# A change to a kernel

A Trainium2 kernel in raw Bass. Each change is traced through the code before it is run; then its result is given, and at the end why.

## The inputs

From the reference program:

~~~python
kernel_name = 'mk_xattn_ffn_d1_seqx_r4_ad2f57'
~~~

The reference program's inputs, by name, type and shape:

~~~text
x: float32 [4, 512, 512]
ctx_2048: float32 [4, 512, 512]
L0_xattn_Wq: float32 [512, 512]
L0_xattn_bq: float32 [512]
L0_xattn_Wkv: float32 [512, 1024]
L0_xattn_bkv: float32 [1024]
L0_xattn_Wp: float32 [512, 512]
L0_xattn_bp: float32 [512]
L0_ffn_router_w: float32 [32, 512]
L0_ffn_expert_bias: float32 [32]
L0_ffn_gate_w: float32 [32, 256, 512]
L0_ffn_up_w: float32 [32, 256, 512]
L0_ffn_down_w: float32 [32, 512, 256]
L0_ffn_shared_gate_w: float32 [256, 512]
L0_ffn_shared_up_w: float32 [256, 512]
L0_ffn_shared_down_w: float32 [512, 256]
~~~

## The kernel

This version passes the check below. Parts that the changes do not touch are left out, as marked.

~~~python
import math
from contextlib import ExitStack
import concourse.bass as bass
from concourse import mybir
F32 = mybir.dt.float32
BF16 = mybir.dt.bfloat16
F16 = mybir.dt.float16
I32 = mybir.dt.int32
U32 = mybir.dt.uint32
I8 = mybir.dt.int8
U8 = mybir.dt.uint8
U16 = mybir.dt.uint16
# ... lines 13 to 15 left out
P = 128
ROUND = 1.5 * 2.0 ** 23
def attention_and_experts(nc, x, ctx_in, wq, wkv, wp, biases, bv, router, ebias, moe_w, out):
    T, D = x.shape
    TK = ctx_in.shape[0]
    DC = D // P
    HD = 32
    H = D // HD
    TT = T // P
    KT = TK // P
    GK = KT // DC
    E = router.shape[1] // DC
    I = D // 2
    TOP = 4
    EW = moe_w.shape[2]
    HALF = TK // 2
    LAG = 7
    BEHIND = 3
    OUT_AT = (9, 10, 11, 13, 14)
    NS = 4
    SURE = T * TOP // P
    RT = SURE + E
    NT = RT + 8
# ... lines 39 to 46 stand in the diff
    LN255 = math.log(255.0)
# ... lines 48 to 53 stand in the diff
            return es.enter_context(nc.sbuf_tensor(name, shape, dt))
        psS = [es.enter_context(nc.psum_tensor(f"psS{c}", [P, HALF], F32)) for c in range(2)]
        psAV = [es.enter_context(nc.psum_tensor(f"psAV{c}", [P, D], F32)) for c in range(2)]
        psT = es.enter_context(nc.psum_tensor("psT", [P, D], F32))
        psP = es.enter_context(nc.psum_tensor("psP", [P, D], F32))
        ident = sb("ident", [P, P], F32)
# ... lines 60 to 62 left out
        logits = sb("logits", [P, TT, E], F32)
# ... lines 64 to 66 left out
        ebias_sb = sb("ebias_sb", [P, E], F32)
        count = sb("count", [P, P], F32)
        count_i = sb("count_i", [P, P], I32)
        count_h = sb("count_h", [P, P], F16)
        part = sb("part", [P, 1], F32)
        part_i = sb("part_i", [P, 1], I32)
        own_rows = sb("own_rows", [P, SHARED], I32)
        WORDS = 50900
        mem = sb("mem", [P, WORDS], F32)
        at = [0]
        def cut(words, dt=F32):
            a = mem[:, at[0]:at[0] + words]
            at[0] += words
            assert at[0] <= WORDS, at[0]
            return a if dt == F32 else a.bitcast(dt)
# ... lines 82 to 91 left out
        xt = cut(D)
# ... lines 93 to 105 left out
        Z = [cut(H) for _ in range(2)]
# ... lines 107 to 116 left out
        bias_rows = mem[0:1, bias_at + 3 * D:bias_at + 3 * 3 * D].bitcast(BF16)[:, 0:9 * D].rearrange(
            "p (r n) -> p r n", r=3)
# ... lines 119 to 124 stand in the diff
        kamax, ksc, krc = cut(H), cut(H), cut(H)
# ... lines 126 to 130 left out
        at[0] = phase_start
# ... lines 132 to 135 left out
        x1 = cut(D)
        xn2 = cut(D)
        at[0] = behind_keys
        p8 = [cut(TK // 4, U8) for _ in range(NS)]
# ... lines 140 to 146 stand in the diff
        xg = [cut(D + E) for _ in range(MU)]
        xT = [cut(D).rearrange("p (c t) -> p c t", c=DC) for _ in range(2)]
        gu = [cut(2 * I) for _ in range(2)]
        sg = [cut(I) for _ in range(2)]
        hid = [cut(I) for _ in range(2)]
        hT = [cut(I).rearrange("p (c t) -> p c t", c=I // P) for _ in range(2)]
# ... lines 153 to 155 left out
        absl, ex, u, lnu, inv, score, sel, full, prod, share = (
            cut(TT * E).rearrange("p (t e) -> p t e", t=TT) for _ in range(10))
        onehot = [cut(TT * E).rearrange("p (t e) -> p t e", t=TT) for _ in range(TOP)]
        maskb = cut(TT * E // 2, BF16)
        top8 = cut(TT * 8).rearrange("p (t k) -> p t k", t=TT)
        top8i = cut(TT * 8, U32).rearrange("p (t k) -> p t k", t=TT)
        topf = cut(TT * TOP).rearrange("p (t k) -> p t k", t=TT)
# ... lines 163 to 174 left out
        pad_of, token_id = cut(NT), cut(TT)
# ... lines 176 to 193 left out
                 for i in range(2)]
# ... lines 195 to 202 stand in the diff
        bankR = psAV[0][:]
        bankX = psAV[1][:]
        bankL = psAV[0][:, 0:NT]
        def sem(name):
            return es.enter_context(nc.semaphore(name))
# ... lines 208 to 211 left out
        av_done = sem("av_done")
# ... lines 213 to 223 left out
        gu_mm = sem("gu_mm")
        gu_ready = sem("gu_ready")
        hT_ready = sem("hT_ready")
        h_ready = sem("h_ready")
# ... lines 228 to 238 left out
        logits_cp = sem("logits_cp")
        passed = sem("passed")
        probs_ready = sem("probs_ready")
        q8_ready = sem("q8_ready")
# ... lines 243 to 250 left out
        r_abs = sem("r_abs")
        r_bias = sem("r_bias")
        r_chain = sem("r_chain")
        r_exp = sem("r_exp")
        r_iota = sem("r_iota")
        r_ln = sem("r_ln")
        r_mask = sem("r_mask")
        r_plus = sem("r_plus")
        r_soft = sem("r_soft")
        r_sqrt = sem("r_sqrt")
        router_ev = sem("router_ev")
# ... lines 262 to 264 left out
        silu_ready = sem("silu_ready")
        tokens_tr = sem("tokens_tr")
# ... lines 267 to 282 left out
        x1_ready = sem("x1_ready")
        x1_stored = sem("x1_stored")
        xT_ready = sem("xT_ready")
        x_again = sem("x_again")
        x_in = sem("x_in")
        xn2_ready = sem("xn2_ready")
        xn2_stored = sem("xn2_stored")
# ... lines 290 to 292 left out
        y_ready = sem("y_ready")
        s_top = sem("r_top")
# ... lines 295 to 299 left out
        share_ready = sem("share_ready")
        share_stored = sem("share_stored")
# ... lines 302 to 310 left out
        half_max = [sem(f"half_max_{i}") for i in range(2)]
# ... lines 312 to 319 left out
        own_in = [sem(f"own_in_{i}") for i in range(MU)]
        probs_moved = [sem(f"probs_moved_{i}") for i in range(NS)]
        queries_moved = [sem(f"queries_moved_{i}") for i in range(2)]
# ... lines 323 to 334 stand in the diff
# ... lines 335 to 404 left out
        def pe_step(pe, tt, l):
# ... lines 406 to 419 left out
            if not isinstance(n, int) or 0 <= n - LAG < TT * H:
                ho, slot, bank = (h - LAG) % H, (l - LAG) % NS, psAV[p if h >= LAG else 1 - p]
# ... lines 422 to 424 left out
# ... lines 425 to 430 stand in the diff
                last.then_inc(av_done, 1)
# ... lines 432 to 442 left out
            if h in OUT_AT:
                pe_finish(pe, t - 1, 1 + OUT_AT.index(h), psAV[1 - p])
            if h == 12:
# ... lines 446 to 457 stand in the diff
                act.wait_ge(q8_ready, t + 2)
                nc.scalar.activation(qst[:, :, 0:3, :], hv(q8).unsqueeze(2).to_broadcast([P, H, 3, HD]),
                                         ACT.Copy).then_inc(q_spread, 1)
# ... lines 461 to 467 left out
            if h == 15 and there(t - 2):
                if due(t - 1):
                    act.wait_ge(router_mm, t - 1)
                nc.scalar.activation(logits[:, t - 2, :] if isinstance(t, int)
                                         else logits[:, bass.ds(t - 2, 1), :].rearrange("p a e -> p (a e)"),
                                         psP[:, 0:E], ACT.Copy).then_inc(logits_cp, 1)
# ... lines 474 to 479 stand in the diff
                if due(t - 1):
                    act.wait_ge(attn_mm, t - 1)
                nc.scalar.activation(anT.rearrange("p c t -> p (c t)"), psT[:], ACT.Copy).then_inc(attn_ev, 1)
            if h == 13 and there(t - 1):
                if due(t):
                    act.wait_ge(attn_mm, t)
                if due(16 * (t - 1)):
# ... lines 487 to 492 stand in the diff
# ... lines 493 to 495 left out
                nc.scalar.activation(p8[slot], S[slot], ACT.Exp, bias=NB[:, slot:slot + 1],
                                         scale=sq[p][:, h:h + 1], accum_out=Z[p][:, h:h + 1]).then_inc(exp_done, 1)
# ... lines 498 to 588 left out
        def pool_step(pool, tt, l):
# ... lines 590 to 628 left out
            if h == 3 and there(t - 2):
# ... lines 630 to 634 left out
                if due(t - 2):
                    pool.wait_ge(xn2_stored, 16 * (t - 2))
                    apart(pool, t)
# ... lines 638 to 643 stand in the diff
            return ap[t * P:(t + 1) * P, :] if isinstance(t, int) else ap[bass.ds(t * P, P), :]
        def sp_ahead(sp, h):
            if h in SHARED_AT:
                piece = SHARED_AT.index(h)
# ... lines 648 to 651 left out
                sp.dma_start(shared_w[:, words], moe_w[E, :, words]).then_inc(shared_in, 16)
# ... lines 653 to 661 stand in the diff
            if h == 3 and there(t + 2):
                sp.wait_ge(query_tr, t + 2)
                apart(sp, t + 2)
                sp.dma_start(xn, rows(xn_dram, t + 2)).then_inc(xn_in, 16)
            if h == 2 and there(t - 1):
                if due(t - 1):
# ... lines 668 to 673 stand in the diff
                    apart(sp, t - 1)
                sp.dma_start(rows(xn2_dram, t - 2)[:, 0:D], xn2).then_inc(xn2_stored, 16)
# ... lines 676 to 702 left out
# ... lines 703 to 709 stand in the diff
                step(eng, TT // 2 - 1, l)
        def pool_constants(pool):
            nc.gpsimd.memset(onesb[:], 1.0).then_inc(r_iota, 1)
# ... lines 713 to 719 left out
            nc.gpsimd.tensor_copy(count[:], count_i[:]).then_inc(r_iota, 1)
            nc.gpsimd.tensor_copy(part[:], part_i[:]).then_inc(r_iota, 1)
            pool.wait_ge(r_iota, 7)
# ... lines 723 to 755 stand in the diff
            if due(k - 1):
                pe.wait_ge(y_ready, k - 1)
            for c in range(I // P):
                last = nc.tensor.matmul(bankY[o], hT[o][:, c, :], w(DC * 2 * I + c * D, D),
# ... lines 760 to 781 stand in the diff
        def dve_hid(dve, k, o):
# ... lines 783 to 827 stand in the diff
            nc.tensor.matmul(bankR, upper[:], maskb, start=True, stop=False)
            for t in range(1, TT):
                nc.tensor.matmul(bankR[:, t * E:TT * E], onesb[:], maskb[:, 0:(TT - t) * E],
                                 start=False, stop=(t == TT - 1))
            for t in range(TT):
                last = nc.tensor.matmul(bankX[:, 0:E], onesb[:], maskb[:, t * E:(t + 1) * E],
                                        start=(t == 0), stop=(t == TT - 1))
            last.then_inc(r_totals, 1)
        def pe_ends(pe):
            pe.wait_ge(r_ends, 1)
            nc.tensor.transpose(bankX[0:E, E:E + P], ends, ident[:]).then_inc(r_totals, 1)
        def pe_experts(pe):
            pe.wait_ge(r_ends, 2)
            nc.tensor.matmul(bankX[:, E + P:E + P + NT], onesb[0:E, :], passed_hot[0:E, :],
                             start=True, stop=True).then_inc(r_totals, 1)
        def pe_list(pe, j):
            pe.wait_ge(list_made, 3 * j + 3)
            for t in range(TT):
                last = nc.tensor.matmul(bankL, place_hot[j % 2][:, t, :], named[j % 2][:, t, :],
# ... lines 847 to 888 stand in the diff
            done = [0]
            def then(instruction):
                done[0] += 1
                instruction.then_inc(r_chain, 1)
                if due(done[0]):
                    dve.wait_ge(r_chain, done[0])
            v_ = nc.vector
            def gate(k):
# ... lines 897 to 959 stand in the diff
# ... lines 960 to 962 left out
            then(v_.tensor_scalar(tiles_of, tiles_of, ROUND, ROUND, ALU.add, ALU.subtract))
            v_.tensor_tensor_scan(ends, ones_e, tiles_of, 0.0, ALU.mult, ALU.add).then_inc(r_ends, 1)
# ... lines 965 to 982 stand in the diff
            then(v_.tensor_scalar(slot_n, slot_n, ROUND, ROUND, ALU.add, ALU.subtract))
            then(v_.scalar_tensor_tensor(slot_i, slot_n, -float(P), slotf, ALU.mult, ALU.add))
            places = count_h[:].unsqueeze(1).to_broadcast([P, TT, P])
            def name_of(j, half):
                if j >= 2:
                    dve.wait_ge(listed, j - 1)
                for t in range(half * TT // 2, (half + 1) * TT // 2):
                    last = v_.tensor_scalar(named[j % 2][:, t, :], count[:, 0:NT], slot_n[:, j, t:t + 1],
                                            token_id[:, t:t + 1], ALU.is_equal, ALU.mult)
                last.then_inc(list_made, 1)
            def place_of(j):
                if j >= 2:
                    dve.wait_ge(listed, j - 1)
                v_.tensor_tensor(place_hot[j % 2], places, slot_i[:, j, :].unsqueeze(2).to_broadcast([P, TT, P]),
                                 ALU.is_equal).then_inc(list_made, 1)
# ... lines 998 to 1014 stand in the diff
            then(v_.tensor_scalar(extraf, ends[:, E - 1:E], 0.5, -SURE / 2.0 + 0.25, ALU.mult, ALU.add))
            then(v_.tensor_scalar(extraf, extraf, ROUND, ROUND, ALU.add, ALU.subtract))
# ... lines 1017 to 1060 stand in the diff
            sp.wait_ge(listed, TOP)
# ... lines 1062 to 1114 left out
        def pool_add(pool, out_rows, values, landed):
            nc.gpsimd.indirect_dma_start(out=out, out_offset=bass.IndirectOffsetOnAxis(out_rows, 0),
                                         in_=values, in_offset=None, compute_op=ALU.add,
                                         bounds_check=T - 1, oob_is_err=False).then_inc(landed, 16)
        def pool_gather_next(pool, kk, l):
            k = MU * kk + l
            pool.wait_ge(share_kept, k - SHARED + 1)
# ... lines 1122 to 1128 stand in the diff
                apart(pool, k)
# ... lines 1130 to 1162 left out
        def pool_early(pool):
# ... lines 1164 to 1187 stand in the diff
        def weights_of(e):
# ... lines 1189 to 1201 stand in the diff
                    pe_hidden(pe, k - 1, 1 - o)
# ... lines 1203 to 1224 left out
        def act_place(act, kk, l, pieces):
            k, i = MU * kk + l, l % 2
            whole = xT_routed[l].rearrange("p c (t b) -> p c t b", t=4)
            for piece in pieces:
                if piece == 0:
                    act.wait_ge(turned, k - SHARED - BY_PE + 1)
# ... lines 1231 to 1237 stand in the diff
                    g, j = (piece - 1) // 2, (piece - 1) % 2
# ... lines 1239 to 1260 left out
        def dve_routed_out(dve, kk, l):
            k, o = MU * kk + l, l % 2
# ... lines 1263 to 1270 stand in the diff
            if not isinstance(k, int):
                dve.wait_ge(added[l % 2], 16 * (turns(kk, l) - 1))
            nc.vector.tensor_copy(tile_rows[l], column(rows_sb, k - SHARED)).then_inc(tile_rows_ready, 1)
        def dve_turn(dve, kk, l, h):
            k, i = MU * kk + l, l % 2
            if h == 0:
                dve.wait_ge(tokens_in[l], 16 * (kk - FIRST + 1))
# ... lines 1278 to 1284 stand in the diff
                    blocks[i][64 * g:64 * g + 64, :, 2 * h:2 * h + 2, :].rearrange("p c t b -> p c (t b)"),
# ... lines 1286 to 1504 left out
            def rest(g, r):
                dve.wait_ge(k_high, 4 * g + r + 1)
                if due(4 * g + r):
                    dve.wait_ge(k_low, 4 * g + r)
                nc.vector.tensor_tensor(hv(kr), hv(ks[r % 2]), kst[r % 2][:, :, 0, :], ALU.subtract).then_inc(k_rest, 1)
# ... lines 1510 to 1646 left out
    D = x.shape[-1]
# ... lines 1648 to 1666 left out
    for name, array in arrays.items():
        array = np.ascontiguousarray(array)
# ... lines 1669 to 1674 left out
~~~

## The check

Each version is built for the chip and then run in the instruction-level simulator with its race detector on. The run must end, and the outputs must be finite and agree with the reference within bounds. A version can fail by a data race, a semaphore race, a deadlock, NaN or inf, wrong values, a read of memory that it has not written, or a refusal by the build. The simulator fills memory that was never written with NaN and refuses most reads of bytes that still belong to an earlier tile. The race detector takes semaphore waits and drains, with what follows from them, as order. Queue order serves between TensorE's matmuls and transposes, except in the row-tile case below; on another engine it does not order a compute instruction's write after an earlier compute instruction's read, whatever the distance. It also counts as data races, when nothing orders them, two engines on one PSUM bank and 32-partition quadrant, reads included; two matmuls from different row tiles of one tiling mode into one bank and quadrant; and two Pool instructions in which different Q7 cores both read or both write the same 16 partitions, the cores being counted from each operand's start partition. A wait on an engine's compute instruction covers its earlier compute instructions. Most reads of SBUF or PSUM bytes last written under another tensor's name are refused, padding included.

## Change 1, to the kernel above

~~~diff
--- before.py
+++ after.py
@@ -39,8 +39,9 @@
     RING = 8
     FREE_RING = 5
     SHARED = TT
-    LIST_AT = (9, 10, 11, 12)
-    AHEAD = 2
+    GATED = TT - 3
+    EARLY = 6
+    TA = TT - 2
     SHARED_PIECES = 4
     SHARED_AT = (5, 6, 7, 8)
     QSCALE = 1.0 / math.sqrt(HD)
@@ -48,6 +49,7 @@
     EPS = 1e-5
     PAIR = 2 * H
     xn2_dram = nc.dram_tensor("xn2_dram", (T, D + E), F32, kind="Internal").ap()
+    gated_dram = nc.dram_tensor("gated_dram", (T, D), F32, kind="Internal").ap()
     xn_dram = nc.dram_tensor("xn_dram", (T, D), F32, kind="Internal").ap()
     with ExitStack() as es:
         def sb(name, shape, dt):
@@ -119,6 +121,7 @@
         vT = cut(DC * TK).rearrange("p (c t) -> p c t", c=DC)
         vT8 = cut(DC * TK // 4, I8).rearrange("p (c t) -> p c t", c=DC)
         ks = [cut(D) for _ in range(2)]
+        gate_w = [mem[:, at[0] - (2 - c) * D:at[0] - (1 - c) * D] for c in range(2)]
         behind_keys = at[0]
         k8 = cut(D // 4, I8)
         kr = cut(D)
@@ -140,7 +143,8 @@
         pT = [cut(TK // 4, U16) for _ in range(NS)]
         xn2T = cut(D).rearrange("p (c t) -> p c t", c=DC)
         qT = [qT0, cut(H * P // 2, BF16).rearrange("p (h q) -> p h q", h=H)]
-        assert at[0] <= WORDS - H * P // 2
+        gate_w = gate_w + [cut(D), xt]
+        assert at[0] <= WORDS - H * P // 2 and 2 * I == D
         at[0] = 0
         MU = 4
         shared_w = cut(EW)
@@ -195,8 +199,7 @@
         assert 2 * place_words + 2 * named_words <= (RING - FREE_RING) * EW
         bankK = (psP[:], psAV[1][:], psAV[0][:], psS[0][:, D:2 * D])
         bankT = psT[:]
-        def bank_of(k):
-            return psAV[0][:] if isinstance(k, int) and k <= AHEAD else bankT
+        bankE = (psS[0][:, 0:I], psS[0][:, D:D + I])
         bankH = psP[:, 0:I]
         bankG = (psS[0][:, 0:D], psS[0][:, D:2 * D])
         bankY = (psS[1][:, 0:D], psS[1][:, D:2 * D])
@@ -323,12 +326,19 @@
         minus_ready = sem("minus_ready")
         scores_made = [sem(f"scores_made_{i}") for i in range(2)]
         tokens_in = [sem(f"tokens_in_{i}") for i in range(4)]
-        y_stored = [sem(f"y_stored_{i}") for i in range(2)]
+        y_stored = [sem(f"y_stored_{i}") for i in range(MU)]
+        gate_w_in = sem("gate_w_in")
+        early_mm = sem("early_mm")
+        early_out = sem("early_out")
+        early_clamped = sem("early_clamped")
+        early_stored = sem("early_stored")
         def due(value):
             return not isinstance(value, int) or value > 0
         def apart(eng, value):
             if not isinstance(value, int):
                 eng.sem_inc(passed, 1)
+        def gated(t):
+            return not isinstance(t, int) or 3 <= t < TT
         def there(t):
             return not isinstance(t, int) or 0 <= t < TT
         def within(n):
@@ -425,6 +435,8 @@
                 pe.wait_ge(probs_ready, n - LAG + 1)
                 if ho == 0 and due(t - 1):
                     pe.wait_ge(x1_ready, t - 1)
+                if ho == 0 and gated(t):
+                    pe.wait_ge(early_out, t - 2)
                 for b in range(KT):
                     last = nc.tensor.matmul(bank[:, ho * HD:(ho + 1) * HD], pb[slot][:, b // 2, b % 2, :],
                                             v[:, b, ho * HD:(ho + 1) * HD], start=(b == 0), stop=(b == KT - 1))
@@ -446,12 +458,23 @@
                 pe_route(pe, t - 2, 0)
             if h == 14:
                 pe_route(pe, t - 2, 1)
+            if h < DC and gated(t):
+                if h == 0:
+                    if isinstance(t, int) and t == 3:
+                        pe.wait_ge(gate_w_in, 16 * DC)
+                    pe.wait_ge(x1_ready, t - 1)
+                    pe.wait_ge(router_ev, t - 2)
+                last = nc.tensor.matmul(psAV[p][:], xn2T[:, h, :], gate_w[h], start=(h == 0), stop=(h == DC - 1))
+                if h == DC - 1:
+                    last.then_inc(early_mm, 1)
         def act_step(act, tt, l):
             n, p, h = PAIR * tt + l, l // H, l % H
             t = 2 * tt + p
             if h == 11 and there(t - 2):
                 if due(t - 1):
                     act.wait_ge(router_tr, t - 1)
+                if gated(t):
+                    act.wait_ge(early_mm, t - 2)
                 nc.scalar.activation(xn2T.rearrange("p c t -> p (c t)"), psT[:], ACT.Copy).then_inc(router_ev, 1)
             if h == 10 and there(t + 1):
                 act.wait_ge(queries_moved[p], 16 * (tt + 1))
@@ -474,6 +497,11 @@
             if h == 0 and there(t + 1):
                 act.wait_ge(query_tr, t + 2)
                 nc.scalar.activation(xnT.rearrange("p c t -> p (c t)"), psT[:], ACT.Copy).then_inc(query_ev, 1)
+            if h == 4 and gated(t):
+                act.wait_ge(early_mm, t - 2)
+                act.wait_ge(xn2_ready, t - 1)
+                act.wait_ge(x1_stored, 16 * (t - 1))
+                nc.scalar.activation(x1, psAV[p][:], ACT.Copy).then_inc(early_out, 1)
             if h == 7 and there(t - 1):
                 if due(t):
                     act.wait_ge(attn_tr, t)
@@ -487,6 +515,8 @@
                     act.wait_ge(x1_stored, 16 * (t - 1))
                 if due(t - 1):
                     act.wait_ge(xn2_ready, t - 1)
+                if gated(t):
+                    act.wait_ge(early_stored, 16 * (t - 2))
                 nc.scalar.activation(x1, psAV[1 - p][:], ACT.Copy, accum_out=x1_sum).then_inc(x1_ready, 1)
             if there(t):
                 slot, use = l % NS, (PAIR // NS) * tt + l // NS
@@ -638,6 +668,10 @@
                     pool.wait_ge(router_tr, t - 2)
                     apart(pool, t)
                 nc.gpsimd.tensor_scalar(xn2, x1, rstd[1], shift[1], ALU.mult, ALU.add).then_inc(xn2_ready, 1)
+            if h == 5 and gated(t):
+                pool.wait_ge(early_out, t - 2)
+                apart(pool, t)
+                nc.gpsimd.tensor_scalar(x1, x1, 7.0, -7.0, ALU.min, ALU.max).then_inc(early_clamped, 1)
             if h == 7 and there(t + 1):
                 pool_scale(pool, t + 1, 1 - p)
         def rows(ap, t):
@@ -653,9 +687,9 @@
             if h == 9:
                 for c in range(2):
                     sp.wait_ge(scores_made[c], (TT - 1) * H + 6)
+                sp.wait_ge(early_stored, 16 * MU)
                 for k in range(MU):
-                    sp.wait_ge(xn2_stored, 16 * (k + 1))
-                    sp.dma_start(xg[k][:, 0:D], rows(xn2_dram, k)[:, 0:D]).then_inc(own_in[k], 16)
+                    sp.dma_start(xg[k][:, 0:D], rows(gated_dram, k)).then_inc(own_in[k], 16)
         def sp_step(sp, tt, l):
             n, p, h = PAIR * tt + l, l // H, l % H
             t = 2 * tt + p
@@ -668,6 +702,13 @@
                     sp.wait_ge(attn_mm, t - 1)
                     apart(sp, t - 1)
                 sp.dma_start(xr, rows(x, t - 1)).then_inc(x_again, 16)
+            if isinstance(n, int) and n == H + 2:
+                for c in range(DC):
+                    sp.dma_start(gate_w[c], moe_w[E, :, c * 2 * I:(c + 1) * 2 * I]).then_inc(gate_w_in, 16)
+            if h == 6 and gated(t):
+                sp.wait_ge(early_clamped, t - 2)
+                apart(sp, t)
+                sp.dma_start(rows(gated_dram, t - 3), x1).then_inc(early_stored, 16)
             if h == 5 and there(t - 2):
                 if due(t - 1):
                     sp.wait_ge(xn2_ready, t - 1)
@@ -703,7 +744,9 @@
         def pairs(eng, step):
             for l in range(PAIR):
                 step(eng, 0, l)
-            with eng.Fori(1, TT // 2 - 1) as tt:
+            for l in range(PAIR):
+                step(eng, 1, l)
+            with eng.Fori(2, TT // 2 - 1) as tt:
                 for l in range(PAIR):
                     step(eng, tt, l)
             for l in range(PAIR):
@@ -723,33 +766,26 @@
             nc.gpsimd.tensor_copy(count_h[:], count[:]).then_inc(r_iota, 1)
         def pe_tokens(pe, k, l):
             pe.wait_ge(own_in[l], 16 * (k // MU + 1))
-            if due(k):
-                pe.wait_ge(xT_ready, k)
-            if k == 0:
-                pe.wait_ge(x1_ready, TT - 1)
-            if k == AHEAD + 1:
-                pe.wait_ge(router_ev, TT)
+            if due(k - GATED):
+                pe.wait_ge(xT_ready, k - GATED)
             for c in range(DC):
-                last = nc.tensor.transpose(bank_of(k)[:, c * P:(c + 1) * P], xg[l][:, c * P:(c + 1) * P], ident[:])
+                last = nc.tensor.transpose(bankT[:, c * P:(c + 1) * P], xg[l][:, c * P:(c + 1) * P], ident[:])
             last.then_inc(tokens_tr, 1)
+        def bank_of(k, o):
+            return bankE[o] if isinstance(k, int) and k < GATED else bankH
         def pe_hidden(pe, k, o):
             pe.wait_ge(h_ready, k + 1)
             if due(k):
                 pe.wait_ge(hT_ready, k)
-            if isinstance(k, int) and k == 0:
-                pe.wait_ge(q8_ready, TT)
-                pe.wait_ge(logits_cp, TT - 2)
-            if isinstance(k, int) and k == 1:
-                pe.wait_ge(logits_cp, TT)
             for c in range(I // P):
-                last = nc.tensor.transpose(bankH[:, c * P:(c + 1) * P], hid[o][:, c * P:(c + 1) * P], ident[:])
+                last = nc.tensor.transpose(bank_of(k, o)[:, c * P:(c + 1) * P], hid[o][:, c * P:(c + 1) * P], ident[:])
             last.then_inc(h_tr, 1)
-        def pe_up(pe, k, o, w, seen=None, xo=None):
-            pe.wait_ge(xT_ready, (k if seen is None else seen) + 1)
-            if due(k - 1):
-                pe.wait_ge(gu_ready, k - 1)
+        def pe_up(pe, k, o, w):
+            pe.wait_ge(xT_ready, k - GATED + 1)
+            if due(k - GATED - 1):
+                pe.wait_ge(gu_ready, k - GATED - 1)
             for c in range(DC):
-                last = nc.tensor.matmul(bankG[o], xT[o if xo is None else xo][:, c, :], w(c * 2 * I, 2 * I), start=(c == 0), stop=(c == DC - 1))
+                last = nc.tensor.matmul(bankG[o], xT[o][:, c, :], w(c * 2 * I, 2 * I), start=(c == 0), stop=(c == DC - 1))
             last.then_inc(gu_mm, 1)
         def pe_down(pe, k, o, w):
             pe.wait_ge(hT_ready, k + 1)
@@ -760,22 +796,27 @@
                                         start=(c == 0), stop=(c == I // P - 1))
             last.then_inc(down_mm, 1)
         def act_tokens(act, k, o):
-            act.wait_ge(tokens_tr, k + 1)
-            if due(k - 1):
-                act.wait_ge(gu_mm, k - 1)
-            nc.scalar.activation(xT[o].rearrange("p c t -> p (c t)"), bank_of(k), ACT.Copy).then_inc(xT_ready, 1)
+            act.wait_ge(tokens_tr, k - GATED + 1)
+            if due(k - GATED - 1):
+                act.wait_ge(gu_mm, k - GATED - 1)
+            nc.scalar.activation(xT[o].rearrange("p c t -> p (c t)"), bankT, ACT.Copy).then_inc(xT_ready, 1)
         def act_hidden(act, k, o):
             act.wait_ge(h_tr, k + 1)
             if due(k - 1):
                 act.wait_ge(down_mm, k - 1)
-            nc.scalar.activation(hT[o].rearrange("p c t -> p (c t)"), bankH, ACT.Copy).then_inc(hT_ready, 1)
+            nc.scalar.activation(hT[o].rearrange("p c t -> p (c t)"), bank_of(k, o), ACT.Copy).then_inc(hT_ready, 1)
+        def gate_of(k, o):
+            return xg[k % MU] if isinstance(k, int) and k < GATED else gu[o]
         def act_silu(act, k, o):
-            act.wait_ge(gu_ready, k + 1)
+            if isinstance(k, int) and k < GATED:
+                act.wait_ge(own_in[k % MU], 16 * (k // MU + 1))
+            else:
+                act.wait_ge(gu_ready, k - GATED + 1)
             if due(k - 1):
                 act.wait_ge(h_ready, k - 1)
-            nc.scalar.activation(sg[o], gu[o][:, 0:I], ACT.Silu).then_inc(silu_ready, 1)
+            nc.scalar.activation(sg[o], gate_of(k, o)[:, 0:I], ACT.Silu).then_inc(silu_ready, 1)
         def dve_gate(dve, k, o):
-            dve.wait_ge(gu_mm, k + 1)
+            dve.wait_ge(gu_mm, k - GATED + 1)
             if due(k - 1):
                 dve.wait_ge(silu_ready, k - 1)
             nc.vector.tensor_scalar(gu[o], bankG[o], 7.0, -7.0, ALU.min, ALU.max).then_inc(gu_ready, 1)
@@ -783,45 +824,46 @@
             dve.wait_ge(silu_ready, k + 1)
             if due(k - 1):
                 dve.wait_ge(h_tr, k - 1)
-            nc.vector.tensor_tensor(hid[o], sg[o], gu[o][:, I:2 * I], ALU.mult).then_inc(h_ready, 1)
+            nc.vector.tensor_tensor(hid[o], sg[o], gate_of(k, o)[:, I:2 * I], ALU.mult).then_inc(h_ready, 1)
         def shared_weights(at0, n):
             return shared_w[:, at0:at0 + n]
         def pe_early(pe):
             for l in range(PAIR):
                 pe_step(pe, TT // 2, l)
                 if l == 1:
-                    pe_tokens(pe, 0, 0)
-                if l == 2:
                     pe.wait_ge(shared_in, 16 * SHARED_PIECES)
-                    pe.wait_ge(half_max[0], TT * H)
-                    pe_up(pe, 0, 0, shared_weights)
-                if l == 4:
-                    pe_tokens(pe, 1, 1)
-                if l == 5:
-                    pe_hidden(pe, 0, 0)
-                if l == 6:
-                    pe.wait_ge(half_max[1], TT * H)
-                    pe_down(pe, 0, 0, shared_weights)
-                if l == 14:
-                    pe_up(pe, 1, 1, shared_weights)
-                    pe_tokens(pe, 2, 2)
-            for k in range(AHEAD, SHARED):
+                    for c in range(2):
+                        pe.wait_ge(half_max[c], TT * H)
+                if 2 <= l < 2 + 2 * EARLY:
+                    k = l // 2 - 1
+                    if l % 2 == 0:
+                        pe_hidden(pe, k, k % 2)
+                    else:
+                        pe_down(pe, k, k % 2, shared_weights)
+            pe.wait_ge(router_ev, TT)
+            pe.wait_ge(logits_cp, TT)
+            for k in range(EARLY, GATED):
+                pe_hidden(pe, k, k % 2)
+                if k > EARLY:
+                    pe_down(pe, k - 1, (k - 1) % 2, shared_weights)
+                if k == GATED - 3:
+                    pe_ranks(pe)
+            for k in range(GATED, SHARED):
                 o, before_o = k % 2, (k - 1) % 2
-                if k + 1 < SHARED:
-                    pe_tokens(pe, k + 1, (k + 1) % MU)
-                pe_hidden(pe, k - 1, before_o)
+                pe_tokens(pe, k, k % MU)
+                if k > GATED:
+                    pe_hidden(pe, k - 1, before_o)
+                pe_down(pe, k - 1, before_o, shared_weights)
+                if k == GATED:
+                    pe.wait_ge(hT_ready, GATED)
+                    pe_ends(pe)
                 pe_up(pe, k, o, shared_weights)
-                pe_down(pe, k - 1, before_o, shared_weights)
-                if k == 5:
-                    pe_ranks(pe)
-                if k == 7:
-                    pe_ends(pe)
-                if k in LIST_AT:
-                    pe_list(pe, LIST_AT.index(k))
-                if k == 10:
-                    pe_experts(pe)
+            pe_list(pe, 0)
             pe_hidden(pe, SHARED - 1, (SHARED - 1) % 2)
             pe_down(pe, SHARED - 1, (SHARED - 1) % 2, shared_weights)
+            pe_experts(pe)
+            for j in range(1, TOP):
+                pe_list(pe, j)
         def pe_ranks(pe):
             pe.wait_ge(r_iota, 2)
             pe.wait_ge(r_mask, 1)
@@ -847,42 +889,58 @@
                                         start=(j == 0 and t == 0), stop=(j == TOP - 1 and t == TT - 1))
             last.then_inc(listed, 1)
         def act_early_out(act, k):
-            o = k % 2
             act.wait_ge(down_mm, k + 1)
-            if k >= 2:
-                act.wait_ge(y_stored[o], 16 * (k // 2))
-            nc.scalar.activation(y[o], bankY[o], ACT.Copy).then_inc(y_ready, 1)
+            if k >= MU:
+                act.wait_ge(y_stored[k % MU], 16 * (k // MU))
+            nc.scalar.activation(y[k % MU], bankY[k % 2], ACT.Copy).then_inc(y_ready, 1)
         def act_early(act):
+            def first(array):
+                return array[:, 0:TA, :]
+            def rest(array):
+                return array[:, TA:TT, :]
             for l in range(PAIR):
-                if l == 27:
-                    act_tokens(act, 2, 0)
                 act_step(act, TT // 2, l)
-                if l == 1:
-                    act_silu(act, 0, 0)
-                    act_hidden(act, 0, 0)
+                if l == 0:
+                    act.wait_ge(logits_cp, TA)
+                    nc.scalar.activation(first(absl), first(logits), ACT.Abs).then_inc(r_abs, 1)
+                    act.wait_ge(r_abs, 1)
+                    nc.scalar.activation(first(ex), first(absl), ACT.Exp, scale=-1.0).then_inc(r_exp, 1)
+                    for k in range(2):
+                        act_silu(act, k, k)
+                if 2 <= l < 2 + 2 * EARLY:
+                    k = l // 2 - 1
+                    if l % 2 == 0:
+                        act_hidden(act, k, k % 2)
+                        if k + 2 < EARLY + 1:
+                            act_silu(act, k + 2, k % 2)
+                    else:
+                        act_early_out(act, k)
+                if l == 3:
+                    act.wait_ge(r_plus, 1)
+                    nc.scalar.activation(first(lnu), first(u), ACT.Ln).then_inc(r_ln, 1)
                 if l == 7:
-                    act_early_out(act, 0)
-                if l == 27:
-                    act_silu(act, 1, 1)
+                    act.wait_ge(r_soft, 1)
+                    nc.scalar.activation(first(score), first(full), ACT.Sqrt).then_inc(r_sqrt, 1)
             act.wait_ge(logits_cp, TT)
-            act.wait_ge(av_done, TT * H)
-            nc.scalar.activation(absl, logits[:], ACT.Abs).then_inc(r_abs, 1)
-            act.wait_ge(r_abs, 1)
-            nc.scalar.activation(ex, absl, ACT.Exp, scale=-1.0).then_inc(r_exp, 1)
-            act_tokens(act, 3, 1)
-            act_hidden(act, 1, 1)
-            act.wait_ge(r_plus, 1)
-            nc.scalar.activation(lnu, u, ACT.Ln).then_inc(r_ln, 1)
-            act_early_out(act, 1)
-            act.wait_ge(r_soft, 1)
-            nc.scalar.activation(score, full, ACT.Sqrt).then_inc(r_sqrt, 1)
-            act_silu(act, 2, 0)
-            for k in range(AHEAD + 1, SHARED):
-                if k + 1 < SHARED:
-                    act_tokens(act, k + 1, (k + 1) % 2)
-                act_hidden(act, k - 1, (k - 1) % 2)
+            nc.scalar.activation(rest(absl), rest(logits), ACT.Abs).then_inc(r_abs, 1)
+            act.wait_ge(r_abs, 2)
+            nc.scalar.activation(rest(ex), rest(absl), ACT.Exp, scale=-1.0).then_inc(r_exp, 1)
+            act.wait_ge(r_plus, 2)
+            nc.scalar.activation(rest(lnu), rest(u), ACT.Ln).then_inc(r_ln, 1)
+            act.wait_ge(r_soft, 2)
+            nc.scalar.activation(rest(score), rest(full), ACT.Sqrt).then_inc(r_sqrt, 1)
+            for k in range(EARLY, GATED):
+                act_hidden(act, k, k % 2)
+                if k + 1 < GATED:
+                    act_silu(act, k + 1, (k + 1) % 2)
+                if k > EARLY:
+                    act_early_out(act, k - 1)
+            for k in range(GATED, SHARED):
+                act_tokens(act, k, k % 2)
+                if k > GATED:
+                    act_hidden(act, k - 1, (k - 1) % 2)
+                act_early_out(act, k - 1)
                 act_silu(act, k, k % 2)
-                act_early_out(act, k - 1)
             act_hidden(act, SHARED - 1, (SHARED - 1) % 2)
             act_early_out(act, SHARED - 1)
         def dve_early(dve):
@@ -897,63 +955,75 @@
                 dve_gate(dve, k, k % 2)
             def hidden(k):
                 dve_hid(dve, k, k % 2)
-            def tokens(k):
-                dve.wait_ge(tokens_tr, k + 1)
-                nc.vector.tensor_copy(xT[k].rearrange("p c t -> p (c t)"), bank_of(k)).then_inc(xT_ready, 1)
+            grid_of = count[:, 0:E].unsqueeze(1)
+            def soft_first(c, turn):
+                dve.wait_ge(r_exp, turn)
+                v_.tensor_scalar(u[:, c, :], ex[:, c, :], 1.0, None, ALU.add).then_inc(r_plus, 1)
+                dve.wait_ge(r_plus, turn)
+                then(v_.tensor_scalar(full[:, c, :], u[:, c, :], -1.0, None, ALU.add))
+                then(v_.tensor_tensor(prod[:, c, :], ex[:, c, :], full[:, c, :], ALU.subtract))
+                then(v_.reciprocal(inv[:, c, :], u[:, c, :]))
+                then(v_.tensor_tensor(prod[:, c, :], prod[:, c, :], inv[:, c, :], ALU.mult))
+                then(v_.tensor_scalar(sel[:, c, :], logits[:, c, :], 0.0, None, ALU.max))
+            def soft_last(c, turn):
+                dve.wait_ge(r_ln, turn)
+                then(v_.tensor_tensor(prod[:, c, :], prod[:, c, :], lnu[:, c, :], ALU.add))
+                v_.tensor_tensor(full[:, c, :], sel[:, c, :], prod[:, c, :], ALU.add).then_inc(r_soft, 1)
+            def choose_first(c, tiles, turn):
+                dve.wait_ge(r_sqrt, turn)
+                dve.wait_ge(r_bias, 16)
+                then(v_.tensor_tensor(sel[:, c, :], score[:, c, :],
+                                      ebias_sb[:].unsqueeze(1).to_broadcast([P, len(tiles), E]), ALU.add))
+                for t in tiles:
+                    last = v_.max(top8[:, t, :], sel[:, t, :])
+                then(last)
+            def choose_last(c, tiles, between):
+                for t in tiles:
+                    last = v_.max_index(top8i[:, t, :], top8[:, t, :], sel[:, t, :])
+                then(last)
+                then(v_.tensor_copy(topf[:, c, :], top8i[:, c, 0:TOP]))
+                grid = grid_of.to_broadcast([P, len(tiles), E])
+                for j in range(TOP):
+                    then(v_.tensor_tensor(onehot[j][:, c, :], grid, topf[:, c, j:j + 1].to_broadcast([P, len(tiles), E]),
+                                          ALU.is_equal))
+                    if j >= 1:
+                        then(v_.tensor_tensor(full[:, c, :], onehot[0][:, c, :] if j == 1 else full[:, c, :],
+                                              onehot[j][:, c, :], ALU.add))
+                    if j in between:
+                        hidden(between[j])
+                v_.tensor_copy(maskb.rearrange("p (t e) -> p t e", t=TT)[:, c, :], full[:, c, :]).then_inc(r_mask, 1)
+            most, last_two = slice(0, TA), slice(TA, TT)
             for l in range(PAIR):
                 dve_step(dve, TT // 2, l)
                 if l == 0:
-                    tokens(0)
-                    gate(0)
+                    dve.wait_ge(logits_cp, TA)
+                    dve.wait_ge(r_iota, 8)
                     hidden(0)
-                    tokens(1)
-            gate(1)
-            hidden(1)
+                    hidden(1)
+                    soft_first(most, 1)
+                    hidden(2)
+                if l == 3:
+                    soft_last(most, 1)
+                    hidden(3)
+                if l == 7:
+                    choose_first(most, range(0, TA), 1)
+                    hidden(4)
+                    choose_last(most, range(0, TA), {1: 5})
+                    then(v_.tensor_scalar(token_id, count[:, 0:TT], float(P), part[:, 0:1], ALU.mult, ALU.add))
             dve.wait_ge(av_done, TT * H)
             dve.wait_ge(router_mm, TT)
             dve.wait_ge(logits_cp, TT)
-            dve.wait_ge(r_iota, 8)
-            dve.wait_ge(r_exp, 1)
-            v_.tensor_scalar(u, ex, 1.0, None, ALU.add).then_inc(r_plus, 1)
-            dve.wait_ge(r_plus, 1)
-            then(v_.tensor_scalar(full, u, -1.0, None, ALU.add))
-            then(v_.tensor_tensor(prod, ex, full, ALU.subtract))
-            then(v_.reciprocal(inv, u))
-            then(v_.tensor_tensor(prod, prod, inv, ALU.mult))
-            then(v_.tensor_scalar(sel, logits[:], 0.0, None, ALU.max))
-            then(v_.tensor_scalar(token_id, count[:, 0:TT], float(P), part[:, 0:1], ALU.mult, ALU.add))
-            dve.wait_ge(r_ln, 1)
-            then(v_.tensor_tensor(prod, prod, lnu, ALU.add))
-            v_.tensor_tensor(full, sel, prod, ALU.add).then_inc(r_soft, 1)
-            gate(2)
-            dve.wait_ge(r_sqrt, 1)
-            dve.wait_ge(r_bias, 16)
-            then(v_.tensor_tensor(sel, score, ebias_sb[:].unsqueeze(1).to_broadcast([P, TT, E]), ALU.add))
-            for t in range(TT):
-                v_.max(top8[:, t, :], sel[:, t, :]).then_inc(s_top, 1)
-            hidden(2)
-            dve.wait_ge(s_top, TT)
-            for t in range(TT):
-                last = v_.max_index(top8i[:, t, :], top8[:, t, :], sel[:, t, :])
-            then(last)
-            gate(3)
-            then(v_.tensor_copy(topf, top8i[:, :, 0:TOP]))
-            grid = count[:, 0:E].unsqueeze(1).to_broadcast([P, TT, E])
-            then(v_.tensor_tensor(onehot[0], grid, topf[:, :, 0:1].to_broadcast([P, TT, E]), ALU.is_equal))
-            hidden(3)
-            then(v_.tensor_tensor(onehot[1], grid, topf[:, :, 1:2].to_broadcast([P, TT, E]), ALU.is_equal))
-            then(v_.tensor_tensor(full, onehot[0], onehot[1], ALU.add))
-            then(v_.tensor_tensor(onehot[2], grid, topf[:, :, 2:3].to_broadcast([P, TT, E]), ALU.is_equal))
-            gate(4)
-            then(v_.tensor_tensor(full, full, onehot[2], ALU.add))
-            then(v_.tensor_tensor(onehot[3], grid, topf[:, :, 3:4].to_broadcast([P, TT, E]), ALU.is_equal))
-            hidden(4)
-            then(v_.tensor_tensor(full, full, onehot[3], ALU.add))
-            v_.tensor_copy(maskb.rearrange("p (t e) -> p t e", t=TT), full).then_inc(r_mask, 1)
+            hidden(6)
+            soft_first(last_two, 2)
+            soft_last(last_two, 2)
+            choose_first(last_two, range(TA, TT), 2)
+            choose_last(last_two, range(TA, TT), {})
+            dve.wait_ge(r_mask, 2)
+            hidden(7)
             then(v_.tensor_tensor(prod, score, full, ALU.mult))
-            gate(5)
+            hidden(8)
             then(v_.tensor_reduce(share_sum, prod, AX.X, ALU.add))
-            hidden(5)
+            hidden(9)
             then(v_.tensor_scalar(share_sum, share_sum, 1e-20, None, ALU.add))
             then(v_.reciprocal(share_sum, share_sum))
             v_.tensor_tensor(share, prod, share_sum.unsqueeze(2).to_broadcast([P, TT, E]), ALU.mult).then_inc(share_ready, 1)
@@ -965,18 +1035,17 @@
             dve.wait_ge(r_ends, 1)
             then(v_.tensor_tensor(base, ends, tiles_of, ALU.subtract))
             then(v_.tensor_scalar(base, base, float(P), None, ALU.mult))
-            gate(6)
+            hidden(10)
             then(v_.tensor_tensor(sel, bankR.rearrange("p (t e) -> p t e", t=TT),
                                   base.unsqueeze(1).to_broadcast([P, TT, E]), ALU.add))
             then(v_.tensor_tensor(prod, onehot[0], sel, ALU.mult))
-            hidden(6)
+            hidden(11)
             then(v_.tensor_reduce(slotf[:, 0, :], prod, AX.X, ALU.add))
             then(v_.tensor_tensor(prod, onehot[1], sel, ALU.mult))
             then(v_.tensor_reduce(slotf[:, 1, :], prod, AX.X, ALU.add))
             then(v_.tensor_tensor(prod, onehot[2], sel, ALU.mult))
-            gate(7)
+            hidden(12)
             then(v_.tensor_reduce(slotf[:, 2, :], prod, AX.X, ALU.add))
-            hidden(7)
             then(v_.tensor_tensor(prod, onehot[3], sel, ALU.mult))
             then(v_.tensor_reduce(slotf[:, 3, :], prod, AX.X, ALU.add))
             then(v_.tensor_scalar(slot_n, slotf, 1.0 / P, -0.5 + 0.5 / P, ALU.mult, ALU.add))
@@ -998,17 +1067,18 @@
             dve.wait_ge(xn2_stored, 16 * TT)
             dve.wait_ge(x1_stored, 16 * TT)
             for j in range(TOP):
-                gate(8 + j)
-                hidden(8 + j)
-                name_of(j, 0)
+                if j < SHARED - GATED:
+                    gate(GATED + j)
+                    name_of(j, 0)
+                    hidden(GATED + j)
+                else:
+                    name_of(j, 0)
                 name_of(j, 1)
                 place_of(j)
                 if j == 0:
                     dve.wait_ge(r_totals, 2)
                     then(v_.tensor_copy(ends_col[0:E, :], bankX[0:E, E:E + 1]))
                     v_.tensor_scalar(passed_hot[0:E, :], count[0:E, 0:NT], ends_col[0:E, :], None, ALU.is_ge).then_inc(r_ends, 1)
-            gate(12)
-            hidden(12)
             dve.wait_ge(listed, TOP)
             then(v_.tensor_scalar(pad_of, bankL, 0.0, 2.0 * T, ALU.is_equal, ALU.mult))
             v_.scalar_tensor_tensor(rows_sb, bankL, -1.0, pad_of, ALU.add, ALU.add).then_inc(rows_ready, 1)
@@ -1017,44 +1087,36 @@
             then(v_.tensor_scalar(extraf, extraf, 0.0, None, ALU.max))
             v_.tensor_copy(extra_sb, extraf).then_inc(r_extra, 1)
             v_.tensor_copy(ends_i, ends).then_inc(r_extra, 1)
-            gate(13)
-            hidden(13)
             dve.wait_ge(r_totals, 3)
             then(v_.tensor_scalar(te_sb, bankX[:, E + P:E + P + NT], E - 1.0, None, ALU.min))
             then(v_.memset(changes[:, 0:1], 0.0))
             then(v_.tensor_tensor(changes[:, 1:NT], te_sb[:, 1:NT], te_sb[:, 0:NT - 1], ALU.not_equal))
             v_.tensor_scalar(after_changes, changes, 16.0, None, ALU.mult).then_inc(te_ready, 1)
-            gate(14)
-            hidden(14)
-            gate(15)
-            hidden(15)
         def load_expert(sp, e, s, piece):
             words = slice(piece * EW // 2, (piece + 1) * EW // 2)
             sp.dma_start(ring[:, s * EW + words.start:s * EW + words.stop], moe_w[e, :, words]).then_inc(expert_in[s], 16)
         def sp_early(sp):
             def tokens(k):
-                sp.dma_start(xg[k % MU][:, 0:D], rows(xn2_dram, k)[:, 0:D]).then_inc(own_in[k % MU], 16)
+                sp.wait_ge(h_ready, k - MU + 1)
+                source = rows(gated_dram, k) if k < GATED else rows(xn2_dram, k)[:, 0:D]
+                sp.dma_start(xg[k % MU][:, 0:D], source).then_inc(own_in[k % MU], 16)
+            sp.wait_ge(early_stored, 16 * GATED)
             for l in range(PAIR):
                 sp_step(sp, TT // 2, l)
-                if l == 5:
-                    for k in range(AHEAD):
-                        sp.wait_ge(tokens_tr, k + 1)
-                        tokens(k + MU)
+                if l in (5, 6, 8, 9):
+                    tokens((5, 6, 8, 9).index(l) + MU)
             sp.wait_ge(x1_stored, 16 * TT)
             sp.wait_ge(xn2_stored, 16 * TT)
             sp.wait_ge(av_done, TT * H)
             sp.wait_ge(router_mm, TT)
             sp.wait_ge(logits_cp, TT)
-            for k in range(AHEAD, SHARED):
-                if k + MU < SHARED:
-                    sp.wait_ge(tokens_tr, k + 1)
-                    tokens(k + MU)
-                if k < AHEAD + FREE_RING:
+            for k in range(2 * MU, SHARED):
+                tokens(k)
+                if k < 2 * MU + FREE_RING:
                     for piece in range(2):
-                        load_expert(sp, k - AHEAD, k - AHEAD, piece)
-                if k == 5:
-                    sp.wait_ge(share_ready, 1)
-                    sp.dma_start(xn2_dram[:, D:D + E].rearrange("(t p) e -> p t e", p=P), share).then_inc(share_stored, 16)
+                        load_expert(sp, k - 2 * MU, k - 2 * MU, piece)
+            sp.wait_ge(share_ready, 1)
+            sp.dma_start(xn2_dram[:, D:D + E].rearrange("(t p) e -> p t e", p=P), share).then_inc(share_stored, 16)
             for s in range(FREE_RING):
                 sp.wait_ge(expert_in[s], 32)
                 sp.sem_inc(expert_there, 1)
@@ -1122,7 +1184,7 @@
             apart(pool, k)
             if isinstance(kk, int):
                 if k - SHARED < BY_PE:
-                    pool.wait_ge(tokens_tr, k + 1)
+                    pool.wait_ge(tokens_tr, k + 1 - GATED)
                 pool_gather(pool, l, rows_sb[:, k - SHARED + MU:k - SHARED + MU + 1])
             else:
                 pool.wait_ge(next_rows_ready, k - SHARED - 2 * MU + 2)
@@ -1164,24 +1226,26 @@
             def add(k):
                 pool.wait_ge(y_ready, k + 1)
                 pool.wait_ge(x1_stored, 16 * (k + 1))
-                pool_add(pool, own_rows[:, k:k + 1], y[k % 2], y_stored[k % 2])
+                pool_add(pool, own_rows[:, k:k + 1], y[k % MU], y_stored[k % MU])
             for l in range(PAIR):
                 pool_step(pool, TT // 2, l)
-                if l == 3:
-                    add(0)
-            for k in range(1, SHARED):
+                if 4 <= l < 4 + 2:
+                    add(l - 4)
+            for k in range(2, SHARED):
                 add(k)
-                if k == SHARED - 4:
-                    pool_first(pool)
+            pool_first(pool)
         def pool_first(pool):
             pool.wait_ge(rows_ready, 1)
             pool.wait_ge(share_stored, 16)
             for l in range(MU):
-                pool.wait_ge(tokens_tr, SHARED - MU + l + 1)
+                if l < GATED - SHARED + MU:
+                    pool.wait_ge(h_ready, SHARED - MU + l + 1)
+                else:
+                    pool.wait_ge(tokens_tr, SHARED - MU + l + 1 - GATED)
                 pool_gather(pool, l, rows_sb[:, l:l + 1])
         def pool_routed(pool):
-            for o in range(2):
-                pool.wait_ge(y_stored[o], 16 * SHARED // 2)
+            for o in range(MU):
+                pool.wait_ge(y_stored[o], 16 * SHARED // MU)
             routed(pool, pool_step_routed, pool_tail)
         def expert_of(eng, k):
             return eng.value_load(column(te_sb[0:1, :], k - SHARED), min_val=0, max_val=E - 1)
@@ -1189,13 +1253,13 @@
             return lambda at0, n: ring[:, bass.ds((e % RING) * EW + at0, n)]
         def pe_gathered(pe, kk, l):
             pe.wait_ge(tokens_in[l], 16 * (kk - FIRST + 1))
-            pe.wait_ge(xT_ready, MU * kk + l)
+            pe.wait_ge(xT_ready, MU * kk + l - GATED)
             for c in range(DC):
                 last = nc.tensor.transpose(bankT[:, c * P:(c + 1) * P], xg[l][:, c * P:(c + 1) * P], ident[:])
             last.then_inc(tokens_tr, 1)
         def pe_up_around(pe, k, w, stationary, between):
-            pe.wait_ge(xT_ready, k + 1)
-            pe.wait_ge(gu_ready, k - 1)
+            pe.wait_ge(xT_ready, k + 1 - GATED)
+            pe.wait_ge(gu_ready, k - 1 - GATED)
             o = between[1]
             for c in range(DC):
                 if c == DC // 2 and between[0]:
@@ -1231,7 +1295,7 @@
                     if isinstance(kk, int) and k - SHARED < BY_PE + MU:
                         act.wait_ge(down_mm, SHARED)
                     else:
-                        act.wait_ge(gu_mm, k - MU + 1)
+                        act.wait_ge(gu_mm, k - MU + 1 - GATED)
                     nc.scalar.activation(xT_routed[l].rearrange("p c t -> p (c t)"),
                                          blocks[i].rearrange("p c t b -> p (c t b)"), ACT.Copy).then_inc(placed, 1)
                 else:
@@ -1263,8 +1327,8 @@
             dve.wait_ge(down_mm, k + 1)
             if not isinstance(kk, int):
                 dve.wait_ge(added[o], 16 * (turns(kk, l) - (l != MU - 1)))
-            elif l < 2:
-                dve.wait_ge(y_stored[o], 16 * SHARED // 2)
+            else:
+                dve.wait_ge(y_stored[l], 16 * SHARED // MU)
             nc.vector.tensor_scalar(y[l], bankY[o], kept[l], None, ALU.mult).then_inc(y_ready, 1)
         def dve_tile_rows(dve, kk, l):
             k = MU * kk + l
@@ -1278,7 +1342,7 @@
                 if isinstance(kk, int) and k - SHARED < BY_PE + 2:
                     dve.wait_ge(down_mm, SHARED)
                 else:
-                    dve.wait_ge(xT_ready, k - 1)
+                    dve.wait_ge(xT_ready, k - 1 - GATED)
             rows_in = slice(64 * h, 64 * h + 64)
             for g in range(2):
                 last = nc.vector.transpose(
~~~

### Trace

1. Hunks in order.
   - Constants: `LIST_AT` and `AHEAD` go; `GATED = TT - 3`, `EARLY = 6` and `TA = TT - 2` arrive.
   - `gated_dram` is new.
   - `gate_w` gets four pieces: two over `ks`, one new cut, and `xt`.
   - `bankE` is two halves of `psS[0]`, replacing the old `bank_of`.
   - There are five new semaphores, and `y_stored` grows to `MU`.
   - PE: gate matmuls of tile t-3 into `psAV[p]`, and a wait on `early_out` before AV.
   - ACT: `early_mm` wait before `xn2T` is rewritten; `early_out` into `x1`; `early_stored` before the next `x1`.
   - Pool clamps `x1`. SP loads `gate_w`, stores `gated_dram`, and prefetches `xg` from it.
   - `pairs` peels tt = 1.
   - Helpers count `xT_ready`, `gu_mm`, `gu_ready` and `tokens_tr` from GATED.
   - `pe_early`, `act_early`, `dve_early`, `sp_early`, `pool_early` and `pool_first` are rewritten. The router runs in two parts.
   - Routed-phase waits shift by GATED.

2. Sizes. The removed code ended at `gate(15)` and `hidden(15)`, so SHARED = TT = 16. Then GATED = 13 and TA = 14. The new DVE code calls hidden(0) to hidden(12) singly and then `GATED + j` for j = 0, 1, 2, which makes 16 tiles and agrees. `h == 15` and `PAIR = 2 * H` give H = 16, D = 512, I = 256, DC = 4.

3. Is `psAV[p]` free when the gate matmul writes it at h 0..3? `x1_ready >= t - 1` means tile t-2, of the same parity, has been evacuated. At t = 3 that is tile 1, and at t = 15 it is tile 13. AV of tile t starts there at h = 7 after `early_out >= t - 2`. During h < 7 the AV goes to `psAV[1 - p]`. This closes.

4. Is `xn2T` the right tile? ACT at h = 11 of step t-1 writes tile t-3 and brings `router_ev` to t-2, which PE awaits. The next rewrite, at h = 11 of step t, waits for `early_mm >= t - 2`. At t = 16 that wait is absent, but ACT already waited for `early_mm >= 13` at h = 4 of t = 15. This closes.

5. Is `x1` overwritten too soon? `early_out` waits for `xn2_ready >= t - 1` and `x1_stored >= 16 * (t - 1)`, so Pool's and SP's reads have ended. The clamp waits on `early_out`, and the store waits on `early_clamped`. The next `x1` waits for `early_stored >= 16 * (t - 2)`. For t = 16 the last value, 16 * 13, was already awaited at t = 15. The place of SP's `x1` store is left out. No fault is printed there.

6. `gate_w` load: four DMAs reach 64, and PE waits for 64 at t = 3. That t is an int because tt = 1 is peeled. The last uses of `ks` and `xt` in setup are left out. SP has passed `query_tr` waits before n = 18. The order against setup cannot be fully read here.

7. `xg` reuse: `tokens(k)` waits for `h_ready >= k - 3`, so hid of tile k-4 is finished, and silu finished before it. In `pool_first`, l = 0 waits for `h_ready` 13 (tile 12). l = 1..3 wait for `tokens_tr` 1..3 (tiles 13..15). These counts hold.

8. PSUM in the shared phase: `bankE[0]` and `bankE[1]` start 512 words apart, so they lie in different banks. `pe_hidden(k)` waits for `hT_ready >= k`, so ACT's earlier read is over. `pe_up` of tile 13 uses bank 1, whose tile-11 read ended before `hT_ready` 13. This closes.

9. `y`: `act_early_out(4)` needs `y_stored[0] >= 16` from add(0) at Pool l = 4, and (5) needs add(1) at l = 5. (6) comes after the steps. `dve_routed_out` awaits 16 * 16 / 4 = 64 per slot, four adds each. This closes.

10. `maskb` is now written in two parts, each raising `r_mask`, yet `pe_ranks` keeps `pe.wait_ge(r_mask, 1)`. Could it read the last two tiles' columns early? DVE has `dve.wait_ge(r_mask, 2)` before `hidden(7)`, so `h_ready >= 8` implies both parts. `pe_ranks` follows `pe_hidden(pe, 10, 0)`, which waits for `h_ready >= 11`. There is no race.

11. That same placement needs the opposite question: what must DVE have done for `h_ready` to reach 11?
    - PE runs `for k in range(EARLY, GATED)`, k = 6..12, with `if k == GATED - 3: pe_ranks(pe)`, so at k = 10.
    - In trip 10, `pe_hidden(pe, 10, 0)` comes first with `pe.wait_ge(h_ready, 11)`. Then comes `pe_down(9)`, and only then `pe_ranks`.
    - DVE issues hidden(7), (8) and (9), which bring `h_ready` to 10, then the share. Next it computes `tiles_of`, `ends` with `r_ends`, `base`, and only after that `hidden(10)`.
    - `tiles_of` is the rounded number of tiles per expert, so it needs the expert totals. The printed code forms these only in `pe_ranks`, in `bankX[:, 0:E]`, followed by `last.then_inc(r_totals, 1)`. The lines that first fill `tiles_of` (960 to 962) are left out, but they stand directly before its rounding and thus before `hidden(10)`. No other printed producer of the totals exists.

12. The cycle in values: `h_ready` stops at 10 and `r_totals` at 0. PE waits for `h_ready` 11 ahead of the ranks, while DVE waits for the totals ahead of hidden(10). No other engine increments either one. The old placement, after k = 5, came after `pe_hidden(4)`. That needed `h_ready` 5, and hidden(4) preceded the mask, so no circle existed there.

13. Could the run stop or fail before this? The l = 0..13 interleaving advances as follows:
    - hidden(2) needs silu(2) at ACT l = 2, which needs PE's hidden(0) at l = 2.
    - `r_ln`, `r_sqrt`, silu(5) at ACT l = 8 and silu(6) at l = 10 all have sources that come earlier.
    - The second router part gets `r_exp`, `r_ln` and `r_sqrt` at 2 from ACT before its k = 6 trip.

    DVE therefore does reach hidden(9).

14. Weighing: the ring in steps 11 and 12 does not depend on timing, since both waits stand in program order on strictly ordered streams. The setup order of `gate_w` in step 6 is only an unread possibility. The expected outcome is a hang in the shared-expert phase, with PE at `pe_hidden` of tile 10 and DVE at the totals.

Verdict before the run: it deadlocks (chance of passing: 4 in 100).

### Result

The version deadlocked.

~~~text
DeadlockException: Deadlock detected!
simulate(): machine quiescent with 10 timeline(s) still parked — deadlock:
  Core 0: DVE waits for PE, PE waits for DVE.
  The program has branches, so an instruction said to be still to come may never run.
  Core 0: DVE is stuck at I-6505 (TensorScalarPtr, kernel.py:1032): r_totals (Sem187) is 0 and must be >= 1. PE I-11346 (Matmult, kernel.py:875) would add 1, but comes 38 instructions after I-11306, where PE is stuck; 2 more instructions would add to it.
  Core 0: PE is stuck at I-11306 (EventSemaphore, just before kernel.py:781): h_ready (Sem119) is 10 and must be >= 11. DVE I-6517 (TensorTensor, kernel.py:827) would add 1, but comes 6 instructions after I-6505, where DVE is stuck; 17 more instructions would add to it.
  Core 0: ACT is stuck at I-4595 (EventSemaphore, just before kernel.py:807): h_tr (Sem120) is 10 and must be >= 11. PE I-11308 (Matmult, kernel.py:781) would add 1, but comes 2 instructions after I-11306, where PE is stuck; 17 more instructions would add to it.
  Core 0: SP is stuck at I-980 (DMACopy, kernel.py:1102): h_ready (Sem119) is 10 and must be >= 11. DVE I-6517 (TensorTensor, kernel.py:827) would add 1, but comes 6 instructions afte
~~~

## Trying a fix

Steps 11 and 12 found it: PE stands at `h_ready` 10 of 11, DVE at `r_totals` 0 of 1. `pe_ranks` must precede `pe_hidden` of tile 10; trip 9 is the latest such trip, and its `h_ready` wait for 10 still implies `r_mask` 2.

~~~diff
--- before.py
+++ after.py
@@ -847,5 +847,5 @@
                 if k > EARLY:
                     pe_down(pe, k - 1, (k - 1) % 2, shared_weights)
-                if k == GATED - 3:
+                if k == GATED - 4:
                     pe_ranks(pe)
             for k in range(GATED, SHARED):
~~~

In trip 9 PE waits for `h_ready` 10, which DVE gives before it needs the totals, so the ring opens. `pe_ends` at k = 13 then finds `r_ends` 1, and `pe_list(pe, 0)` precedes the `pe_hidden` of tile 15, so `listed` 1 arrives in time. The banks `psAV` were already released through `router_ev`. What remains is a fault that the hang hid, such as a race over reused memory whose `cut` lines are left out. Chance of passing: 77 in 100.

The patched version passed the check.

The run confirms the forecast in the simulator; it was not tried on a chip. The patch cures the fault by moving `pe_ranks` one trip earlier, with no wait added and no part of the change given up. The feared race over reused memory did not show. `pe.wait_ge(r_mask, 1)` is still a count short of the two halves of `maskb`; the order comes from `pe_hidden`, so raising it to 2 would be clearer but is not needed.

## Why change 1 failed

The deciding rule comes from the code: a ring closes when, on each of two streams, a wait stands in front of the increment that the other stream needs. Before the change, the highest `h_ready` count that PE awaited ahead of `pe_ranks` was 5, which DVE gave before it wrote `maskb`. A chip would hang too (not run). The Trainium skill's page on debugging hangs gives an unsatisfiable set of semaphore waits as a usual cause.

The trace in hindsight. The trace's forecast of a hang was right, and by the real cause: steps 11 and 12 decided it, and they hold. Step 11 inferred from left-out lines that the wait for the totals stands before the rounding of `tiles_of`; kernel.py:1032, the line just ahead of that rounding, confirms it. Step 13's claim that DVE reaches hidden(9) is confirmed by `h_ready` at 10. Step 6 left the order of the `gate_w` loads against setup open; the patched version keeps the same loads and passed, so no fault showed there. Step 1 is wrong in a detail that decides nothing: `bankE` is not two halves of `psS[0]` but the first `I` = 256 words of each of two 512-word banks in it.

To carry over. When producer work such as `pe_ranks` is moved among numbered tiles, compare the highest tile count its engine must have awaited by then with the highest count the consumer engine raises before it waits for that producer's result.
